# A change to a kernel

A Trainium2 kernel in raw Bass. Each change is traced through the code before it is run; then its result is given, and at the end why.

## The inputs

The reference program's inputs, by name, type and shape:

~~~text
x: float32 [8, 128, 512]
ctx_4096: float32 [8, 128, 512]
pos_BxS2: int32 [8, 128]
mask_BxSxS2_ik0: int32 [8, 128, 128]
mask_1x1xSxS2_ff0: float32 [1, 1, 128, 128]
mask_SxS2_bk0: bool [128, 128]
g_xattn: float32 [4]
g_ffn: float32 [4]
L0_xattn_Wq: float32 [512, 4096]
L0_xattn_Wk: float32 [512, 1024]
L0_xattn_Wv: float32 [512, 1024]
L0_xattn_Wo: float32 [4096, 512]
L0_ffn_base_W: float32 [512, 512]
L0_ffn_gate_W: float32 [28, 512]
L0_ffn_lora_A: float32 [28, 8, 512]
L0_ffn_lora_B: float32 [28, 512, 8]
L1_xattn_q_proj_w: float32 [4096, 512]
L1_xattn_k_proj_w: float32 [1024, 512]
L1_xattn_v_proj_w: float32 [1024, 512]
L1_xattn_o_proj_w: float32 [512, 4096]
L1_xattn_q_norm_w: float32 [128]
L1_xattn_k_norm_w: float32 [128]
L1_ffn_qweight: int32 [512, 512]
L1_ffn_scales: float32 [8192, 1]
L1_ffn_zeros: float32 [8192, 1]
L1_ffn_bias: float32 [512]
L2_xattn_w_q: float32 [512, 512]
L2_xattn_w_k: float32 [128, 512]
L2_xattn_w_v: float32 [128, 512]
L2_xattn_w_out: float32 [512, 512]
L2_ffn_gate_w: float32 [16, 512]
L2_ffn_w_gate_up: float32 [16, 256, 512]
L2_ffn_w_down: float32 [16, 512, 128]
L2_ffn_shared_w_gate_up: float32 [1024, 512]
L2_ffn_shared_w_down: float32 [512, 512]
L3_xattn_Wq: float32 [4096, 512]
L3_xattn_Wk: float32 [1024, 512]
L3_xattn_Wv: float32 [1024, 512]
L3_xattn_Wo: float32 [512, 4096]
L3_xattn_q_norm_w: float32 [128]
L3_xattn_k_norm_w: float32 [128]
L3_ffn_gate_w: float32 [8, 512]
L3_ffn_gate_b: float32 [8]
L3_ffn_expert_w: float32 [8, 512, 512]
L3_ffn_expert_b: float32 [8, 512]
~~~

## The kernel

This version passes the check below. Parts that the changes do not touch are left out, as marked.

~~~python
from collections import defaultdict
from contextlib import ExitStack
import numpy as np
import concourse.bass as bass
from concourse import mybir
F32 = mybir.dt.float32
F32R = mybir.dt.float32r
I32 = mybir.dt.int32
U8 = mybir.dt.uint8
I8 = mybir.dt.int8
ALU = mybir.AluOpType
ACT = mybir.ActivationFunctionType
AX = mybir.AxisListType.X
P = 128
NB = 8
T = NB * P
D = 512
CH = D // P
G = 8
R = 4
HG = R * P
PIECE = 1024
HALF = PIECE // 2
SLOTS = 9
RAWS = 2
EPS = 1e-5
MASKED = -1e9
FMIN = float(np.finfo(np.float32).min)
MAX_POS, THETA = 512, 10000.0
# ... lines 30 to 35 stand in the diff
LANDING = 0.4
FAR = -3.0e38
KINDS = ("rope", "norm", "plain", "norm")
class Signal:
    def __init__(self, sem, by=1):
        self.sem, self.by, self.made, self.numbers, self.counting = sem, by, 0, {}, True
    def of(self, key):
        return self.sem, self.by * (self.numbers.get(key, 0) if self.counting else self.numbers[key])
    def now(self, key):
        self.made += 1
        if self.counting:
            self.numbers[key] = self.made
        assert self.numbers[key] == self.made, key
        return self.sem, self.by
class Counting:
    def issue(self, *args, **more):
        return self
    wait_ge = then_inc = dma_start = indirect_dma_start = memset = matmul = transpose = activation = issue
    tensor_tensor = tensor_scalar = scalar_tensor_tensor = tensor_copy = tensor_reduce = reciprocal = issue
    bn_stats = bn_aggr = issue
class Schedule:
    def __init__(self, sublayers):
        self.events = defaultdict(list)
        self.steady = set()
        self.plan, self.landing, self.asked = [], [], 0
        self.items, self.slot_of, self.ready = [], {}, defaultdict(list)
        self.slot_free = [(s, None, -1) for s in range(SLOTS)]
# ... lines 63 to 69 stand in the diff
        self.events[i].append((order, len(self.events[i]), name, args, needs, frees))
    def need(self, rows, i, order, kind="float"):
        numbers = [self.asked + m for m in range(len(rows))]
        self.asked += len(rows)
        self.plan.extend((i, order, n, half, kind, row) for n, row in zip(numbers, rows)
                         for half in range(2 if kind in ("float", "quantised") else 1))
        return numbers
    def norm(self, i, stage, b, late=False):
# ... lines 78 to 80 left out
    def parts(self, i, order, name, b, count, **more):
        places = [(i, order)] + [(i + 1, later) for later in (6, 12, 22, 28, 34, 44, 48, 54, 61)]
        for part, (j, place) in enumerate(places[:count]):
# ... lines 84 to 87 left out
        units = [(g, b) for b in range(NB) for g in range(G)] if plain else [(g, b) for g in range(G) for b in range(NB)]
        self.first[layer], self.units[layer] = first, units
# ... lines 90 to 127 left out
        self.weights0 = low + out
# ... lines 129 to 135 left out
    def ffn1(self, done_at, _):
        self.weights1 = self.need(range(2), done_at[0] + 1, 67, "quantised")
        self.at(done_at[0], 1, "fill_pick")
        for b, i in enumerate(done_at):
            self.norm(i, "ffn1", b)
            self.at(i + 1, 67, "ffn1", b, needs=self.weights1,
                    frees=[(n, "ffn1", b, i + 1.7) for n in self.weights1] if b == NB - 1 else ())
        return [i + 2 for i in done_at]
    def ffn2(self, done_at, base):
# ... lines 145 to 147 left out
        first, experts = done_at[-1], SHARED_TILES + E2
        self.steps2 = [(e + j, half) for e in range(0, experts, 2) for half in range(2) for j in range(2)]
        for e in range(0, experts, 2):
            i, row = first + 2 * e, base + 3 * (e // 2)
            self.weights2.append(self.need([row], i, 74) + self.need([row + 1], i + 1, 74) + self.need([row + 2], i + 1, 75))
        for n, (e, half) in enumerate(self.steps2):
            up, down = self.weights2[e // 2][e % 2], self.weights2[e // 2][2]
            self.at(first + n, 74, "up", n, needs=[up], frees=[(up, "gate_up", (n, 1), first + n + 0.7)] if half else ())
# ... lines 156 to 180 stand in the diff
        first, row, done_at = 1, 0, [0] * NB
        for s in range(sublayers):
            layer = s // 2
            if s % 2 == 0:
                plain = KINDS[layer] == "plain"
                place = [b * G if plain else b for b in range(NB)]
                if s:
                    first = max(first + G * NB, *(done_at[b] + 1 - place[b] for b in range(NB)))
                for b in range(NB):
                    i = max(done_at[b], first + place[b] - 2) if s else first + place[b] - 1
                    self.norm(i, f"attn{layer}", b, plain and b > 1)
                done_at = self.attention(layer, first, row)
# ... lines 193 to 202 stand in the diff
            sources = 2 if kind == "quantised" else 1
            if self.raw_left < sources:
                return
            raws = [(self.raw_next + m) % RAWS for m in range(sources)]
# ... lines 207 to 219 left out
        item = self.landing[0]
# ... lines 221 to 243 left out
        end = max(self.events)
# ... lines 245 to 260 left out
def build(nc, io, out, sublayers=8):
    with ExitStack() as ctx:
        def sb(name, shape, dt=F32):
            return ctx.enter_context(nc.sbuf_tensor(name, shape, dt))
        def pb(name, width):
            return ctx.enter_context(nc.psum_tensor(name, [P, width], F32))
        signals = []
        def signal(name, by=1):
            signals.append(Signal(ctx.enter_context(nc.semaphore(name)), by))
            return signals[-1]
# ... lines 271 to 277 stand in the diff
        qT = [sb(f"qT_{k}", [P, HG], F32R) for k in "hl"]
        kT = [sb(f"kT_{k}", [P, P], F32R) for k in "hl"]
        v = [sb(f"v_{k}", [P, VSLOTS, P], F32R) for k in "hl"]
        spare = [sb(f"spare_{k}", [P, 2 * P], F32R) for k in "hl"]
        hsT = [m[0:HL // 2, :] for m in spare]
        vall = [m[:, 0:P] for m in spare]
        S = sb("S", [P, 2, HG])
        W = sb("W", [P, 2, HG])
# ... lines 286 to 293 stand in the diff
        xn = sb("xn", [P, 2, D])
        raw = sb("raw", [P, RAWS, HALF])
        routers = [sb(f"routers_{k}", [P, CH * (E2 + E3)], F32R) for k in "hl"]
        bias = sb("bias", [LO_ROW + E3 + 1, D], F32R)
        pick1 = spare[1][0:LO_ROW + E3 + 1, P:2 * P]
        choiceT = spare[0][0:LO_ROW + E3 + 1, P:2 * P]
        gates = sb("gates", [P, 8])
        comb = sb("comb", [P, NB, E2])
# ... lines 302 to 309 left out
        mv = sb("mv", [P, 2, 2])
        rstd = sb("rstd", [P, 2, 2])
        ss = sb("ss", [P, 8])
        rn = sb("rn", [P, 2, 8])
        nmx = sb("nmx", [P, 2, R])
        den = sb("den", [P, 2, R])
        rden = sb("rden", [P, 2, R])
# ... lines 317 to 323 stand in the diff
        B_sc = pb("B_sc", 512)
        B_pt = pb("B_pt", 512)
        B_oT = pb("B_oT", 512)
        B_out = pb("B_out", 512)
        qkv, qk_turned, scored, p_turned, pv, attn_out = (
# ... lines 329 to 338 stand in the diff
            signal(n) for n in ("const", "stat", "normed_x", "xnT_lo", "dequant", "v_lo", "summed", "normed", "roped_v",
                                "qT_lo", "kT_lo"))
        sc_read, masked, maxed, rden_done, pT_lo, oT_lo, x_add, mask2_made = (
            signal(n) for n in ("sc_read", "masked", "maxed", "rden", "pT_lo", "oT_lo", "x_add", "mask2"))
        route, low_read, low_gap, low_scaled, hsT_lo, pick_made, route_max, comb_made, silu, act_made, act_lo = (
# ... lines 344 to 362 stand in the diff
            return KINDS[layer], g, b, at % 2, at % VSLOTS
        def owner(layer, u):
            return (layer, u - u % G) if KINDS[layer] == "plain" else (layer, u)
        def scores_bank(kind, k):
            return (B_out, "out") if kind == "plain" and k else (B_sc, "sc")
        def halves(item):
            n, half, row = item["piece"], item["half"], item["row"]
            if item["kind"] in ("float", "quantised"):
                return [m[:, plan.slot_of[n], half * HALF:(half + 1) * HALF] for m in ring]
            if item["kind"] == "ctx":
                return [m[:, :, cols(row)] for m in ctxT]
            return [m[:, :] for m in routers]
        def landing_place(item):
# ... lines 376 to 384 stand in the diff
            read = {}
            def bank_free(*names):
                for name in names:
                    if name in read:
                        pe.wait_ge(*read[name])
            def piece(n):
                for i in plan.ready[n]:
                    pe.wait_ge(*piece_lo[plan.items[i]["engine"]].of(i))
                return tuple(m[:, plan.slot_of[n], :] for m in ring)
            def products(dst, pairs, more=()):
                steps = [s for (ah, al), (bh, bl) in pairs for s in ((ah, bh), (ah, bl), (al, bh))] + list(more)
                for n, (a, b) in enumerate(steps):
                    last = pe.matmul(dst, a, b, start=n == 0, stop=n == len(steps) - 1)
                return last
            def xn_cols(c, b):
                return tuple(m[:, c, cols(b)] for m in xnT)
            def ctx_cols(c, b):
                return tuple(m[:, c, cols(b)] for m in ctxT)
# ... lines 403 to 413 stand in the diff
                kind, g, b, k, vs = unit(layer, u)
                if kind == "plain" and g:
                    return
# ... lines 417 to 422 left out
                for i in plan.ready[plan.ctx[b]]:
                    pe.wait_ge(*piece_lo[plan.items[i]["engine"]].of(i))
# ... lines 425 to 534 left out
            def down(n):
# ... lines 536 to 539 left out
                for j in range(HB):
                    bank, name = banks2[j]
# ... lines 542 to 544 left out
            def route3(b, part):
# ... lines 546 to 548 left out
            def turn_choice(b):
                pe.wait_ge(*chosen.of(b))
                bank_free("pt")
                pe.transpose(B_pt[0:LO_ROW + E3 + 1, 0:P], choice, ident[:, :]).then_inc(*choice_turned.now(b))
                read["pt"] = choiceT_made.of(b)
            def add_bias(b):
                pe.wait_ge(*choiceT_made.of(b))
# ... lines 556 to 574 stand in the diff
        def scalar_program(act):
            v_reader, sq_reader, W_reader, qT_reader, oT_reader, pT_reader, spare_reader = {}, [], {}, [], [], [], []
            def copy(dst, src, scale=1.0):
                return act.activation(dst, src, ACT.Copy, scale=scale)
            def load_x(b):
                act.dma_start(X[:, b, :], io["x"][b]).then_inc(*x_in[b].now(0))
            def load_small(name, dst, src):
                act.dma_start(dst, src).then_inc(*small[name].now(0))
            def rows(vec):
# ... lines 584 to 711 left out
            def up(n):
                k = n % 2
                bank = (B_qkv, B_qkT)[k]
# ... lines 715 to 717 left out
                else:
                    act.wait_ge(*exped.of((2, len(plan.units[2]) - 1)))
                act.activation(S[:, k, :], bank[:, 0:512], ACT.Tanh, scale=0.5).then_inc(*tanh2.now(n))
# ... lines 721 to 724 left out
                copy(acts[k][0][:, :], S[:, k, :]).then_inc(*act_hi.now(n))
                reader[:] = [down_done.of((n, HB - 1))]
                W_reader[k] = [act_made.of(n)]
# ... lines 728 to 737 stand in the diff
        def vector_program(dve):
            S_reader = {}
            def sub(dst, a, b):
                return dve.tensor_tensor(dst, a, b, ALU.subtract)
# ... lines 742 to 744 left out
            def stepped(ins):
                ins.then_inc(*route.now(route.made))
            def prologue():
                dve.wait_ge(*small["mask0"].of(0))
# ... lines 749 to 760 left out
            def ln_stats(stage, b):
# ... lines 762 to 764 left out
                else:
                    dve.wait_ge(*x_in[b].of(0))
                if stat.made:
                    dve.wait_ge(stat.sem, stat.made)
                dve.bn_stats(st6[:, :], X[:, b, :]).then_inc(*stat.now(("part", stage, b)))
                dve.wait_ge(*stat.of(("part", stage, b)))
                if normed_x.made > 1:
                    dve.wait_ge(normed_x.sem, normed_x.made - 1)
                dve.bn_aggr(mv[:, k, :], st6[:, :]).then_inc(*stat.now((stage, b)))
            def ln_apply(stage, b):
                k = ln_place[stage, b]
# ... lines 776 to 782 stand in the diff
                sub(xnT[1][:, :, cols(b)], B_pt[:, :].rearrange("p (c t) -> p c t", c=CH), f32(xnT[0][:, :, cols(b)])
                    ).then_inc(*xnT_lo.now((stage, b)))
            def split(i):
                item = plan.items[i]
                src = landing_place(item)
                if item["kind"] == "quantised":
                    dve.wait_ge(*landed[item["raws"][0]].of(i))
                    dve.wait_ge(*landed[item["raws"][1]].of(i))
                    dve.tensor_tensor(src, src.bitcast(I32), raw[:, item["raws"][1], :], ALU.subtract
                                      ).then_inc(*dequant.now(("shift", i)))
                    dve.wait_ge(*dequant.of(("shift", i)))
                    dve.wait_ge(*scales_in.of(i))
                    dve.tensor_tensor(src, src, scales[item["half"]], ALU.mult).then_inc(*dequant.now(("scale", i)))
                if item["engine"] == "dve":
                    hi, lo = halves(item)
                    dve.wait_ge(*piece_hi.of(i))
                    sub(lo, src, f32(hi)).then_inc(*piece_lo["dve"].now(i))
            def project(layer, u):
# ... lines 801 to 899 left out
            def add_to_x(b, bank, factor, key):
                if b in x_last:
                    dve.wait_ge(*x_last[b])
                dve.scalar_tensor_tensor(out=X[:, b, :], in0=bank[:, :], scalar=factor, in1=X[:, b, :], op0=ALU.mult,
                                         op1=ALU.add).then_inc(*x_add.now(key))
                x_last[b] = x_add.of(key)
# ... lines 906 to 1044 left out
            def route3(b, part):
                if part == 0:
                    dve.wait_ge(*logits.of(("ffn3", b)))
                    dve.wait_ge(*small["gate_b"].of(0))
                    then()
                    dve.tensor_tensor(rt[:, 4, 0:E3], B_sc[:, 0:E3], gate_b[:, :], ALU.add).then_inc(*logits_read.now(b))
                    dve.wait_ge(*logits_read.of(b))
                    softmax("ffn3", b, rt[:, 1, 0:E3], rt[:, 4, 0:E3], E3)
                if part == 1:
                    first_max_a(r1[:, 3:4], rt[:, 1, 0:E3], E3)
                if part == 2:
# ... lines 1056 to 1063 stand in the diff
                    then()
                    dve.tensor_copy(choice[:, LO_ROW:LO_ROW + E3], rt[:, 2, 0:E3]).then_inc(*chosen.now(b))
            def turn_choice(b):
                dve.wait_ge(*choice_turned.of(b))
                if b:
                    dve.wait_ge(*biased.of(b - 1))
                dve.tensor_copy(choiceT, B_pt[0:LO_ROW + E3 + 1, 0:P]).then_inc(*choiceT_made.now(b))
# ... lines 1071 to 1088 stand in the diff
        def pool_program(pool):
            v_reader = {}
            def prologue():
                pool.memset(pw[:, :], -0.5).then_inc(*pw_made.now(0))
                pool.wait_ge(*small["pos"].of(0))
                for b in range(NB):
                    pool.indirect_dma_start(out=tables[:, b, :], out_offset=None, in_=io["rope"],
                                            in_offset=bass.IndirectOffsetOnAxis(ap=pos[:, b:b + 1], axis=0)
                                            ).then_inc(*rope_in[b].now(0))
                pool.wait_ge(*pw_made.of(0))
            def ln_stats(stage, b):
# ... lines 1100 to 1111 left out
            def project(layer, u):
# ... lines 1113 to 1130 left out
                else:
# ... lines 1132 to 1138 left out
                    pool.tensor_tensor(v[1][:, vs, :], f32(vall[1]), tables[:, g, :], ALU.mult
                                       ).then_inc(*v_group.now((layer, u)))
                if kind != "plain":
                    v_reader[vs] = pv.of((layer, u))
            def normalise_p(layer, u):
                k = unit(layer, u)[3]
                W3 = W[:, k, :].rearrange("p (r k) -> p r k", r=R)
# ... lines 1146 to 1153 stand in the diff
        def sync_program(sync):
            def raw_free(item, m):
                if item["before"][m] is None:
                    return
                before = plan.items[item["before"][m]]
                if before["kind"] == "quantised" and item["raws"][m] == before["raws"][1]:
                    sync.wait_ge(*dequant.of(("scale", before["id"])))
                else:
                    sync.wait_ge(*piece_lo[before["engine"]].of(before["id"]))
            def load(i):
                item = plan.items[i]
                kind, row, part = item["kind"], item["row"], cols(item["half"], HALF)
                k = item["raws"][0]
                raw_free(item, 0)
                if kind == "quantised":
# ... lines 1169 to 1174 left out
                    else:
                        sync.wait_ge(*roped_v.of((0, len(plan.units[0]) - 1)))
                    sync.dma_start(scales[item["half"]], io["scales"][row][:, part]).then_inc(*scales_in.now(i))
                elif kind == "routers":
                    sync.dma_start(raw[:, k, 0:CH * (E2 + E3)], io["routers"]).then_inc(*landed[k].now(i))
                elif kind == "ctx":
                    sync.dma_start(raw[:, k, :], io["ctxT"][row]).then_inc(*landed[k].now(i))
                else:
                    sync.dma_start(raw[:, k, :], io["pieces"][row][:, part]).then_inc(*landed[k].now(i))
            def fill_tables():
# ... lines 1185 to 1198 stand in the diff
        ln_place = {args: n % 2 for n, args in enumerate(args for name, args in plan.order if name == "ln_stats")}
        for program in (tensor_program, scalar_program, vector_program, pool_program, sync_program):
            program(Counting())
# ... lines 1202 to 1210 left out
def _chunks(w):
    return w.reshape(CH, P, -1).transpose(1, 0, 2)
def _two(w):
    return [w[:, 0:2].reshape(P, PIECE), w[:, 2:4].reshape(P, PIECE)]
# ... lines 1215 to 1231 left out
def _layout(i):
    pieces = _big(i["L0_xattn_Wq"], i["L0_xattn_Wk"], i["L0_xattn_Wv"], i["L0_xattn_Wo"])
# ... lines 1234 to 1245 left out
    gu += [w.T for w in i["L2_ffn_w_gate_up"]]
    dn = [sdn[:, k * P:(k + 1) * P].T for k in range(SHARED_TILES)] + [w.T for w in i["L2_ffn_w_down"]]
    for e in range(0, SHARED_TILES + E2, 2):
# ... lines 1249 to 1256 stand in the diff
    groups = np.arange(P) // hd
    def grouped(z):
# ... lines 1259 to 1264 stand in the diff
        "quant": np.stack(_two(_chunks(i["L1_ffn_qweight"].T))),
        "zeros": grouped(i["L1_ffn_zeros"]),
        "scales": grouped(i["L1_ffn_scales"]),
# ... lines 1268 to 1289 left out
    io = {n[3:]: nc.dram_tensor(n, a.shape, mybir.dt.from_np(a.dtype), kind="ExternalInput").ap() for n, a in arrays.items()}
# ... lines 1291 to 1295 left out
~~~

## The check

Each version is built for the chip and then run in the instruction-level simulator with its race detector on. The run must end, and the outputs must be finite and agree with the reference within bounds. A version can fail by a data race, a semaphore race, a deadlock, NaN or inf, wrong values, a read of memory that it has not written, or a refusal by the build. The simulator fills memory that was never written with NaN and refuses most reads of bytes that still belong to an earlier tile. The race detector takes semaphore waits and drains, with what follows from them, as order. Queue order serves between TensorE's matmuls and transposes, except in the row-tile case below; on another engine it does not order a compute instruction's write after an earlier compute instruction's read, whatever the distance. It also counts as data races, when nothing orders them, two engines on one PSUM bank and 32-partition quadrant, reads included; two matmuls from different row tiles of one tiling mode into one bank and quadrant; and two Pool instructions in which different Q7 cores both read or both write the same 16 partitions, the cores being counted from each operand's start partition. A wait on an engine's compute instruction covers its earlier compute instructions. Most reads of SBUF or PSUM bytes last written under another tensor's name are refused, padding included.

## Change 1, to the kernel above

~~~diff
--- before.py
+++ after.py
@@ -30,6 +30,9 @@
 E0, RANK, LORA_SCALE = 28, 8, 2.0
 E2, SHARED_TILES = 16, 4
 E3 = 8
+TILES3 = T // P + E3 - 1
+SLOT_ROWS = E3 * T + T
+CLEAR = 512
 LO_ROW = 32
 HL = E0 * RANK
 VSLOTS = 6
@@ -63,7 +66,7 @@
         self.raw_next, self.raw_left, self.raw_by = 0, RAWS, [None] * RAWS
         self.order = []
         self.first, self.units, self.five, self.tables = {}, {}, {}, {}
-        self.ctx, self.weights0, self.weights1, self.weights2, self.weights3 = {}, [], [], [], []
+        self.ctx, self.weights0, self.weights1, self.weights2 = {}, [], [], []
         self.lay_out(sublayers)
         self.run()
     def at(self, i, order, name, *args, needs=(), frees=()):
@@ -156,25 +159,26 @@
             self.at(first + n + 1, 75, "down", n, needs=[down],
                     frees=[(down, "down", (n, NB // 2 - 1), first + n + 1.7)] if half and e % 2 else ())
         return [first + len(self.steps2) - 1 + b for b in range(NB)]
-    def ffn3(self, done_at, base):
+    def ffn3(self, done_at, _):
         for b, i in enumerate(done_at):
             self.norm(i, "ffn3", b)
             self.parts(i + 1, 72, "route3", b, 4, needs=[self.routers])
+            self.at(i + 2, 62, "rank3", b)
             self.at(i + 3, 3, "turn_choice", b)
+            self.at(i + 2, 64, "slots3", b)
+            self.at(i + 3, 24, "scatter3", b)
             self.at(i + 3, 40, "add_bias", b)
         self.at(done_at[0], 1, "clear_choice")
-        first = max(done_at[b] + 2 - b for b in range(NB))
-        for e in range(0, E3, 2):
-            for j in range(2):
-                row = base + 2 * (e + j)
-                self.weights3.append(self.need([row, row + 1], first + e // 2 * NB, 74 + j))
-            for b in range(NB):
-                i = first + e // 2 * NB + b
-                for j in range(2):
-                    w = self.weights3[e + j]
-                    self.at(i, 74 + j, "expert", e + j, b, needs=w,
-                            frees=[(n, "ffn3", (e + j, b), i + 0.7) for n in w] if b == NB - 1 else ())
-        return [first + (E3 // 2 - 1) * NB + b for b in range(NB)]
+        first = done_at[-1] + 4
+        self.at(first, 0, "table3")
+        for t in range(TILES3):
+            self.at(first + 1 + max(0, t - 2), 10, "fetch3", t)
+            self.at(first + 1 + t, 15, "turn3", t)
+            self.at(first + 1 + t, 20, "split3", t)
+            self.at(first + 2 + t, 35, "tile3", t)
+        for b in range(NB):
+            self.at(first + TILES3 + 3, b, "collect3", b)
+        return [first + TILES3 + 3] * NB
     def lay_out(self, sublayers):
         self.ctx = {b: self.need([b], 1 + b, 70.5, "ctx")[0] for b in range(NB)}
         self.routers = self.need([0], 40, 0, "routers")[0]
@@ -193,10 +197,14 @@
                 row += 5 if plain else 5 * G
             else:
                 done_at = (self.ffn0, self.ffn1, self.ffn2, self.ffn3)[layer](done_at, row)
-                row += (4, 0, 3 * (SHARED_TILES + E2) // 2, 2 * E3)[layer]
+                row += (4, 0, 3 * (SHARED_TILES + E2) // 2, 0)[layer]
         self.plan.sort(key=lambda x: x[:4])
         for b in range(1, NB):
             self.at(max(0, b - 2), 1, "load_x", b)
+        if 3 in self.first:
+            for n in range(SLOT_ROWS // CLEAR):
+                self.at(self.first[1] + 8 + 2 * n, 47, "clear_slots", n)
+            self.at(self.first[3] + 8, 0, "fill_dispatch3")
     def fetch(self, now):
         while self.plan:
             _, _, n, half, kind, row = self.plan[0]
@@ -271,7 +279,6 @@
         plan = Schedule(sublayers)
         X = sb("X", [P, NB, D])
         xnT = [sb(f"xnT_{k}", [P, CH, T], F32R) for k in "hl"]
-        ctxT = [sb(f"ctxT_{k}", [P, CH, T], F32R) for k in "hl"]
         ring = [sb(f"ring_{k}", [P, SLOTS, PIECE], F32R) for k in "hl"]
         qk = sb("qk", [P, (R + 1) * P])
         sq = sb("sq", [P, (R + 1) * P])
@@ -286,8 +293,6 @@
         pT = [sb(f"pT_{k}", [P, HG], F32R) for k in "hl"]
         oT = [sb(f"oT_{k}", [P, HG], F32R) for k in "hl"]
         tables = sb("tables", [P, NB, P])
-        mask0 = [sb("mask0_keep", [P, NB, P], I8), sb("mask0_minus", [P, NB, P], I8)]
-        mask2 = mask0[0][:, :, :].rearrange("p b k -> p (b k)").bitcast(F32)[:, 0:P]
         mask13 = sb("mask13", [P, P])
         mask2u = sb("mask2u", [P, P], U8)
         ident = sb("ident", [P, P])
@@ -317,7 +322,40 @@
         rt = sb("rt", [P, 8, E0])
         r1 = sb("r1", [P, 16])
         hs = sb("hs", [P, 2, HL])
+        with ExitStack() as until_last_layer:
+            def early(name, shape, dt):
+                return until_last_layer.enter_context(nc.sbuf_tensor(name, shape, dt))
+            ctxT = [early(f"ctxT_{k}", [P, CH, T], F32R) for k in "hl"]
+            mask0 = [early("mask0_keep", [P, NB, P], I8), early("mask0_minus", [P, NB, P], I8)]
+            mask2 = mask0[0][:, :, :].rearrange("p b k -> p (b k)").bitcast(F32)[:, 0:P]
+        raw3 = sb("raw3", [P, 3, CH * D])
+        y3 = sb("y3", [P, 4, D])
+        before3, ones3 = sb("before3", [P, P], F32R), sb("ones3", [P, P], F32R)
+        onehot3, count3 = sb("onehot3", [P, NB, E3], F32R), sb("count3", [P, NB + 1, E3], F32R)
         choice = hs[:, 0, 0:LO_ROW + E3 + 1]
+        def f32(ap):
+            return ap.bitcast(F32)
+        def cols(n, width=P):
+            return slice(n * width, (n + 1) * width)
+        dispatch = tables[:, :, :].rearrange("p a n -> p (a n)")
+        def places(start, *shape, dt=F32):
+            size = int(np.prod(shape))
+            ap = dispatch[:, start:start + size].bitcast(dt) if dt != F32 else dispatch[:, start:start + size]
+            return ap.rearrange("p (a n) -> p a n", a=shape[0]) if len(shape) == 2 else ap
+        DISPATCH3 = 2 * P + 80 + 2 * TILES3 + 1
+        both3 = places(0, 2 * P)
+        region3, steps3, upto3 = places(256, E3), places(264, NB), places(272, E3, E3)
+        tile_rows3, lane3, tile_no3 = places(336, TILES3), places(351, 1), places(352, TILES3)
+        slot3, slot3_i = places(528, NB), places(536, NB, dt=I32)
+        y_row3, y_row3_i = places(544, NB), places(552, NB, dt=I32)
+        tiles3, end3, coef3, shift3 = places(560, E3), places(568, E3), places(576, E3), places(584, E3)
+        expert3, row3 = places(592, TILES3), places(608, TILES3)
+        weight3_i, row3_i = places(624, TILES3, dt=I32), places(640, TILES3, dt=I32)
+        work3, past3 = places(656, TILES3, E3), places(784, TILES3, E3 - 1)
+        rows3 = [m[:, k, :] for m in (S, W) for k in range(2)]
+        collected3 = [raw3[:, b // CH, cols(b % CH, D)] for b in range(NB)]
+        slots_x = nc.dram_tensor("slots_x", (SLOT_ROWS, D), F32).ap()
+        slots_y = nc.dram_tensor("slots_y", (TILES3 * P, D), F32).ap()
         scales = [tables[:, :, :].rearrange("p a n -> p (a n)")[:, h * HALF:(h + 1) * HALF] for h in range(2)]
         B_qkv = pb("B_qkv", 1024)
         B_qkT = pb("B_qkT", 1024)
@@ -329,10 +367,13 @@
             signal(n) for n in ("qkv", "qk_turned", "scored", "p_turned", "pv", "attn_out"))
         ln_turned, low_done, low_turned, ffn0_done, ffn1_done, logits, gate_up, down_done = (
             signal(n) for n in ("ln_turned", "low", "low_turned", "ffn0", "ffn1", "logits", "gate_up", "down"))
-        choice_turned, biased, ffn3_done = (signal(n) for n in ("choice_turned", "biased", "ffn3"))
+        choice_turned, biased, ranked, counted, rows_turned, tile_done = (
+            signal(n) for n in ("choice_turned", "biased", "ranked", "counted", "rows_turned", "tile_done"))
         tanhed, xnT_hi, piece_hi, v_hi, qk_copied, squared, qT_hi, kT_hi, exped, pT_hi, oT_hi = (
             signal(n) for n in ("tanhed", "xnT_hi", "piece_hi", "v_hi", "qk_copied", "squared", "qT_hi", "kT_hi", "exped",
                                 "pT_hi", "oT_hi"))
+        rows_hi, weight_hi = signal("rows_hi"), signal("weight_hi")
+        y_copied = {"act": signal("y_copied_act"), "dve": signal("y_copied_dve")}
         low_copied, gap_exp, route_exp, hsT_hi, tanh2, act_hi = (
             signal(n) for n in ("low_copied", "gap_exp", "route_exp", "hsT_hi", "tanh2", "act_hi"))
         const, stat, normed_x, xnT_lo, dequant, v_lo, summed, normed, roped_v, qT_lo, kT_lo = (
@@ -344,19 +385,22 @@
             signal(n) for n in ("route", "low_read", "low_gap", "low_scaled", "hsT_lo", "pick", "route_max", "comb", "silu",
                                 "act", "act_lo"))
         logits_read, chosen, choiceT_made = (signal(n) for n in ("logits_read", "chosen", "choiceT"))
+        onehot_made, slot_made, tabled, rows_lo = (signal(n) for n in ("onehot", "slot", "tabled", "rows_lo"))
+        weight_lo = {"dve": signal("weight_lo_dve"), "pool": signal("weight_lo_pool")}
         variance, rstd_done, mean_square, rms, roped, v_group, probs, pw_made = (
             signal(n) for n in ("variance", "rstd", "mean_square", "rms", "roped", "v_group", "probs", "pw"))
         piece_lo = {"dve": signal("piece_lo_dve"), "pool": signal("piece_lo_pool")}
         rope_in = [signal(f"rope{b}", 16) for b in range(NB)]
         landed = [signal(f"landed{k}", 16) for k in range(RAWS)]
+        cleared, dispatch_in, y_stored = signal("cleared", 16), signal("dispatch_in", 16), signal("y_stored", 16)
+        scattered = [signal(f"scattered{b}", 16) for b in range(4)]
+        rows_in = [signal(f"rows_in{k}", 16) for k in range(4)]
+        weight_in = [signal(f"weight_in{k}", 16) for k in range(3)]
+        y_in = [signal(f"y_in{b}", 16) for b in range(NB)]
         scales_in, cols_in, stored = signal("scales_in", 16), signal("cols_in", 16), signal("stored", 16)
         x_in = [signal(f"x_in{b}", 16) for b in range(NB)]
         small = {n: signal(f"{n}_in", 16) for n in ("ident", "g_xattn", "g_ffn", "pos", "mask0", "mask13", "mask2", "norm_w0",
                                                     "norm_w1", "norm_w2", "norm_w3", "groupmask", "gate_b", "rev", "bias")}
-        def f32(ap):
-            return ap.bitcast(F32)
-        def cols(n, width=P):
-            return slice(n * width, (n + 1) * width)
         def unit(layer, u):
             g, b = plan.units[layer][u]
             at = plan.first[layer] + u
@@ -376,9 +420,17 @@
             src = raw[:, item["raws"][0], 0:CH * (E2 + E3) if item["kind"] == "routers" else HALF]
             return src.rearrange("p (c t) -> p c t", c=CH) if item["kind"] == "ctx" else src
         freed_by = {"qkv": qkv, "attn_out": attn_out, "low": low_done, "ffn0": ffn0_done, "ffn1": ffn1_done,
-                    "gate_up": gate_up, "down": down_done, "ffn3": ffn3_done}
+                    "gate_up": gate_up, "down": down_done}
         banks2 = [(B_out, "out"), (B_sc, "sc"), (B_pt, "pt"), (B_oT, "oT")]
-        banks3 = [(B_out, "out"), (B_oT, "oT"), (B_qkv[:, 0:D], "qkv"), (B_qkv[:, D:2 * D], "qkv second")]
+        def normed_rows(stage, b):
+            if stage == "ffn3" and b % 4 > 1:
+                return raw[:, b % 2, :]
+            return xn[:, ln_place[stage, b], :]
+        turn_banks3, banks3 = [(B_pt, "pt"), (B_sc, "sc")], [(B_out, "out"), (B_oT, "oT")]
+        def y_by(t):
+            return ("act", "dve")[t % 2]
+        def weight3(t):
+            return [m[:, 2 * (t % 4):2 * (t % 4) + 2, :].rearrange("p s n -> p (s n)") for m in ring]
         acts = [pT, oT]
         HB, HH = NB // 2, HL // 2
         def tensor_program(pe):
@@ -403,11 +455,10 @@
             def two(w0, w1, c, width=D):
                 return tuple(m[:, cols(c % 2, width)] for m in (w0, w1)[c // 2])
             def ln_turn(stage, b):
-                k = ln_place[stage, b]
                 pe.wait_ge(*normed_x.of((stage, b)))
                 bank_free("pt")
                 for c in range(CH):
-                    t = pe.transpose(B_pt[:, cols(c)], xn[:, k, cols(c)], ident[:, :])
+                    t = pe.transpose(B_pt[:, cols(c)], normed_rows(stage, b)[:, cols(c)], ident[:, :])
                 t.then_inc(*ln_turned.now((stage, b)))
                 read["pt"] = xnT_lo.of((stage, b))
             def project(layer, u):
@@ -556,19 +607,41 @@
                 bank_free("oT")
                 pe.matmul(B_oT[:, :], choiceT, bias[:, :], start=True, stop=True).then_inc(*biased.now(b))
                 read["oT"] = x_add.of(("bias3", b))
-            def expert(e, b):
-                w0, w1 = (piece(n) for n in plan.weights3[e])
-                if e == 0 and b == 0 and "qkv" in read:
-                    read["qkv second"] = read["qkv"]
-                bank, name = banks3[(2 * b + e % 2) % 4]
+            def rank3(b):
+                pe.wait_ge(*onehot_made.of(b))
+                bank_free("sc")
+                pe.matmul(B_sc[:, 0:E3], before3[:, :], onehot3[:, b, :], start=True, stop=False)
+                pe.matmul(B_sc[:, 0:E3], ones3[:, :], count3[:, b, :], start=False, stop=True).then_inc(*ranked.now(b))
+                read["sc"] = slot_made.of(("read", b))
+            def table3():
+                pe.wait_ge(*onehot_made.of(("count", NB - 1)))
+                bank_free("oT")
+                pe.matmul(B_oT[:, 0:E3], ones3[:, :], count3[:, NB, :], start=True, stop=True).then_inc(*counted.now(0))
+                read["oT"] = tabled.of("steps")
+            def turn3(t):
+                bank, name = turn_banks3[t % 2]
+                pe.wait_ge(*rows_in[t % 4].of(t))
                 bank_free(name)
-                products(bank[:, :], [(xn_cols(c, b), two(w0, w1, c)) for c in range(CH)]).then_inc(*ffn3_done.now((e, b)))
-                read[name] = x_add.of(("ffn3", e, b))
+                for c in range(CH):
+                    n = pe.transpose(bank[:, cols(c)], rows3[t % 4][:, cols(c)], ident[:, :])
+                n.then_inc(*rows_turned.now(t))
+                read[name] = rows_lo.of(t)
+            def tile3(t):
+                bank, name = banks3[t % 2]
+                pe.wait_ge(*rows_lo.of(t))
+                for by in ("pool", "dve"):
+                    pe.wait_ge(*weight_lo[by].of(t))
+                bank_free(name)
+                w = weight3(t)
+                products(bank[:, :], [(xn_cols(c, t % NB), tuple(m[:, cols(c, D)] for m in w)) for c in range(CH)]
+                         ).then_inc(*tile_done.now(t))
+                read[name] = y_copied[y_by(t)].of(t)
             pe.wait_ge(*small["ident"].of(0))
             parts = {"ln_turn": ln_turn, "project": project, "turn_q": turn_q, "split_k": split_k, "scores": scores,
                      "turn_p": turn_p, "times_v": times_v, "attn_out": output, "low": low, "turn_low": turn_low,
                      "ffn0": ffn0, "ffn1": ffn1, "route2": route2, "up": up, "down": down, "route3": route3,
-                     "turn_choice": turn_choice, "add_bias": add_bias, "expert": expert}
+                     "turn_choice": turn_choice, "add_bias": add_bias, "rank3": rank3, "table3": table3, "turn3": turn3,
+                     "tile3": tile3}
             for name, args in plan.order:
                 if name in parts:
                     parts[name](*args)
@@ -728,10 +801,30 @@
             def route3(b, part):
                 if part == 0:
                     softmax("ffn3", b, E3, rt[:, 4, 0:E3])
+            def turn3(t):
+                act.wait_ge(*rows_turned.of(t))
+                if t >= NB:
+                    act.wait_ge(*tile_done.of(t - NB))
+                copy(xnT[0][:, :, cols(t % NB)], turn_banks3[t % 2][0][:, :].rearrange("p (c t) -> p c t", c=CH)
+                     ).then_inc(*rows_hi.now(t))
+            def split3(t):
+                act.wait_ge(*weight_in[t % 3].of(t))
+                if t > 3:
+                    act.wait_ge(*tile_done.of(t - 4))
+                for half in range(2):
+                    part = cols(half, 2 * D)
+                    copy(weight3(t)[0][:, part], raw3[:, t % 3, part]).then_inc(*weight_hi.now((t, half)))
+            def tile3(t):
+                if y_by(t) == "act":
+                    act.wait_ge(*tile_done.of(t))
+                    if t > 3:
+                        act.wait_ge(*y_stored.of(t - 4))
+                    copy(y3[:, t % 4, :], banks3[t % 2][0][:, :]).then_inc(*y_copied["act"].now(t))
             prologue()
             parts = {"load_x": load_x, "ln_turn": ln_turn, "split": split, "project": project, "turn_q": turn_q,
                      "split_k": split_k, "scores": scores, "exp": exp, "turn_p": turn_p, "times_v": times_v, "low": low,
-                     "turn_low": turn_low, "route2": route2, "up": up, "route3": route3}
+                     "turn_low": turn_low, "route2": route2, "up": up, "route3": route3, "turn3": turn3, "split3": split3,
+                     "tile3": tile3}
             for name, args in plan.order:
                 if name in parts:
                     parts[name](*args)
@@ -776,7 +869,12 @@
                 dve.wait_ge(*rstd_done.of((stage, b)))
                 if ln_turned.numbers and normed_x.made > 1:
                     dve.wait_ge(ln_turned.sem, normed_x.made - 1)
-                dve.tensor_scalar(xn[:, k, :], X[:, b, :], mv[:, k, 0:1], rstd[:, k, 1:2], ALU.subtract, ALU.mult
+                if stage == "ffn3" and b > 3:
+                    dve.wait_ge(*scattered[b % 4].of(b - 4))
+                elif stage == "ffn3" and b > 1:
+                    last = [item for item in plan.items if b % 2 in item["raws"]][-1]
+                    dve.wait_ge(*piece_lo[last["engine"]].of(last["id"]))
+                dve.tensor_scalar(normed_rows(stage, b), X[:, b, :], mv[:, k, 0:1], rstd[:, k, 1:2], ALU.subtract, ALU.mult
                                   ).then_inc(*normed_x.now((stage, b)))
             def ln_turn(stage, b):
                 dve.wait_ge(*xnT_hi.of((stage, b)))
@@ -1056,8 +1154,15 @@
                     first_max_b(rt[:, 2, 0:E3], E3)
                 if part == 3:
                     then()
-                    dve.tensor_scalar(comb[:, b, 0:E3], rt[:, 2, 0:E3], gates[:, 7:8], None, ALU.mult
-                                      ).then_inc(*comb_made.now(("ffn3", b)))
+                    if b == 0:
+                        dve.wait_ge(*dispatch_in.of(0))
+                        dve.tensor_copy(before3[:, :], both3[:, 0:P])
+                        dve.tensor_copy(ones3[:, :], both3[:, P:2 * P])
+                        dve.tensor_scalar(count3[:, 0, :], region3, 0.0, None, ALU.mult).then_inc(*onehot_made.now("zero"))
+                    dve.tensor_copy(onehot3[:, b, :], rt[:, 2, 0:E3]).then_inc(*onehot_made.now(b))
+                    dve.wait_ge(*onehot_made.of(b))
+                    dve.tensor_tensor(count3[:, b + 1, :], f32(count3[:, b, :]), f32(onehot3[:, b, :]), ALU.add
+                                      ).then_inc(*onehot_made.now(("count", b)))
                     if b:
                         dve.wait_ge(*choice_turned.of(b - 1))
                     stepped(dve.tensor_copy(choice[:, 0:E3], rt[:, 2, 0:E3]))
@@ -1071,18 +1176,86 @@
             def add_bias(b):
                 dve.wait_ge(*biased.of(b))
                 add_to_x(b, B_oT, gates[:, 7:8], ("bias3", b))
-            def expert(e, b):
-                dve.wait_ge(*ffn3_done.of((e, b)))
-                if e == 0:
-                    dve.wait_ge(*comb_made.of(("ffn3", b)))
-                add_to_x(b, banks3[(2 * b + e % 2) % 4][0], comb[:, b, e:e + 1], ("ffn3", e, b))
+            def slots3(b):
+                dve.wait_ge(*ranked.of(b))
+                if b:
+                    dve.wait_ge(*slot_made.of(("sum", b - 1)))
+                dve.tensor_tensor(work3[:, 0, :], B_sc[:, 0:E3], region3, ALU.add).then_inc(*slot_made.now(("read", b)))
+                dve.wait_ge(*slot_made.of(("read", b)))
+                dve.tensor_tensor(work3[:, 1, :], work3[:, 0, :], f32(onehot3[:, b, :]), ALU.mult
+                                  ).then_inc(*slot_made.now(("pick", b)))
+                dve.wait_ge(*slot_made.of(("pick", b)))
+                dve.tensor_reduce(slot3[:, b:b + 1], work3[:, 1, :], AX, ALU.add).then_inc(*slot_made.now(("sum", b)))
+                dve.wait_ge(*slot_made.of(("sum", b)))
+                dve.tensor_copy(slot3_i[:, b:b + 1], slot3[:, b:b + 1]).then_inc(*slot_made.now(b))
+            def table3():
+                def per_tile(ap, n):
+                    return ap.unsqueeze(1).to_broadcast([P, TILES3, n])
+                counts = work3[:, 0:E3, :]
+                dve.wait_ge(*counted.of(0))
+                dve.tensor_tensor(counts, B_oT[:, 0:E3].unsqueeze(2).to_broadcast([P, E3, NB]),
+                                  steps3.unsqueeze(1).to_broadcast([P, E3, NB]), ALU.is_gt).then_inc(*tabled.now("steps"))
+                dve.wait_ge(*tabled.of("steps"))
+                dve.tensor_reduce(tiles3, counts, AX, ALU.add).then_inc(*tabled.now("tiles"))
+                dve.wait_ge(*tabled.of("tiles"))
+                dve.tensor_tensor(counts, upto3, tiles3.unsqueeze(1).to_broadcast([P, E3, E3]), ALU.mult
+                                  ).then_inc(*tabled.now("upto"))
+                dve.tensor_scalar(coef3, tiles3, -float(P), float(T), ALU.mult, ALU.add).then_inc(*tabled.now("coef"))
+                dve.wait_ge(*tabled.of("upto"))
+                dve.tensor_reduce(end3, counts, AX, ALU.add).then_inc(*tabled.now("end"))
+                dve.wait_ge(*tabled.of("end"))
+                dve.tensor_tensor(past3, per_tile(end3[:, 0:E3 - 1], E3 - 1),
+                                  tile_no3.unsqueeze(2).to_broadcast([P, TILES3, E3 - 1]), ALU.is_le
+                                  ).then_inc(*tabled.now("past"))
+                dve.wait_ge(*tabled.of("past"))
+                dve.tensor_tensor(work3[:, :, 0:E3 - 1], past3, per_tile(coef3[:, 0:E3 - 1], E3 - 1), ALU.mult
+                                  ).then_inc(*tabled.now("jumps"))
+                dve.tensor_reduce(expert3, past3, AX, ALU.add).then_inc(*tabled.now("expert"))
+                dve.wait_ge(*tabled.of("jumps"))
+                dve.tensor_reduce(row3, work3[:, :, 0:E3 - 1], AX, ALU.add).then_inc(*tabled.now("jump"))
+                dve.wait_ge(*tabled.of("expert"))
+                dve.tensor_scalar(weight3_i, expert3, float(P), lane3, ALU.mult, ALU.add).then_inc(*tabled.now("weights"))
+                dve.wait_ge(*tabled.of("jump"))
+                dve.tensor_tensor(row3_i, row3, tile_rows3, ALU.add).then_inc(*tabled.now("rows"))
+                dve.tensor_tensor(shift3, end3, tiles3, ALU.subtract).then_inc(*tabled.now("start"))
+                dve.wait_ge(*tabled.of("start"))
+                dve.scalar_tensor_tensor(out=shift3, in0=shift3, scalar=float(P), in1=region3, op0=ALU.mult,
+                                         op1=ALU.subtract).then_inc(*tabled.now("shift"))
+                dve.wait_ge(*tabled.of("shift"))
+                dve.tensor_tensor(work3[:, 0:NB, :], f32(onehot3[:, :, :]), shift3.unsqueeze(1).to_broadcast([P, NB, E3]), ALU.mult
+                                  ).then_inc(*tabled.now("shifts"))
+                dve.wait_ge(*tabled.of("shifts"))
+                dve.tensor_reduce(y_row3, work3[:, 0:NB, :], AX, ALU.add).then_inc(*tabled.now("y"))
+                dve.wait_ge(*tabled.of("y"))
+                dve.tensor_tensor(y_row3_i, y_row3, slot3, ALU.add).then_inc(*tabled.now("y_rows"))
+            def turn3(t):
+                dve.wait_ge(*rows_hi.of(t))
+                sub(xnT[1][:, :, cols(t % NB)], turn_banks3[t % 2][0][:, :].rearrange("p (c t) -> p c t", c=CH),
+                    f32(xnT[0][:, :, cols(t % NB)])).then_inc(*rows_lo.now(t))
+            def split3(t):
+                hi, lo = weight3(t)
+                for half, width in ((0, 2 * D), (1, D)):
+                    part = slice(half * 2 * D, half * 2 * D + width)
+                    dve.wait_ge(*weight_hi.of((t, half)))
+                    ins = sub(lo[:, part], raw3[:, t % 3, part], f32(hi[:, part]))
+                ins.then_inc(*weight_lo["dve"].now(t))
+            def tile3(t):
+                if y_by(t) == "dve":
+                    dve.wait_ge(*tile_done.of(t))
+                    if t > 3:
+                        dve.wait_ge(*y_stored.of(t - 4))
+                    dve.tensor_copy(y3[:, t % 4, :], banks3[t % 2][0][:, :]).then_inc(*y_copied["dve"].now(t))
+            def collect3(b):
+                dve.wait_ge(*y_in[b].of(0))
+                add_to_x(b, collected3[b], gates[:, 7:8], ("ffn3", b))
             prologue()
             parts = {"ln_stats": ln_stats, "ln_apply": ln_apply, "ln_turn": ln_turn, "split": split, "project": project,
                      "normalise": normalise, "fill_tables": fill_tables, "turn_q": turn_q, "split_k": split_k, "mask": mask,
                      "probs": denominators, "turn_p": turn_p, "times_v": times_v, "attn_out": output, "low": low,
                      "turn_low": turn_low, "ffn0": ffn0, "fill_pick": fill_pick, "ffn1": ffn1, "route2": route2, "up": up,
                      "down": down, "clear_choice": clear_choice, "route3": route3, "turn_choice": turn_choice,
-                     "add_bias": add_bias, "expert": expert}
+                     "add_bias": add_bias, "slots3": slots3, "table3": table3, "turn3": turn3, "split3": split3,
+                     "tile3": tile3, "collect3": collect3}
             for name, args in plan.order:
                 if name in parts:
                     parts[name](*args)
@@ -1146,8 +1319,48 @@
                 pool.wait_ge(*rden_done.of((layer, u)))
                 pool.tensor_tensor(W3, W3, rden[:, k, :].unsqueeze(2).to_broadcast([P, R, P]), ALU.mult
                                    ).then_inc(*probs.now((layer, u)))
+            def scatter3(b):
+                pool.wait_ge(*slot_made.of(b))
+                pool.wait_ge(*normed_x.of(("ffn3", b)))
+                if b == 0:
+                    pool.wait_ge(*cleared.of(SLOT_ROWS // CLEAR - 1))
+                pool.indirect_dma_start(out=slots_x, out_offset=bass.IndirectOffsetOnAxis(ap=slot3_i[:, b:b + 1], axis=0),
+                                        in_=normed_rows("ffn3", b), in_offset=None).then_inc(*scattered[b % 4].now(b))
+            def fetch3(t):
+                if t == 0:
+                    pool.wait_ge(*tabled.of("rows"))
+                    for b in range(NB - 4, NB):
+                        pool.wait_ge(*scattered[b % 4].of(b))
+                    pool.wait_ge(*p_turned.of((3, len(plan.units[3]) - 1)))
+                    pool.wait_ge(*qkv.of((3, len(plan.units[3]) - 1)))
+                if t > 3:
+                    pool.wait_ge(*rows_turned.of(t - 4))
+                pool.indirect_dma_start(out=rows3[t % 4], out_offset=None, in_=slots_x,
+                                        in_offset=bass.IndirectOffsetOnAxis(ap=row3_i[:, t:t + 1], axis=0)
+                                        ).then_inc(*rows_in[t % 4].now(t))
+                if t > 2:
+                    pool.wait_ge(*weight_lo["dve"].of(t - 3))
+                    pool.wait_ge(*weight_lo["pool"].of(t - 3))
+                pool.indirect_dma_start(out=raw3[:, t % 3, :], out_offset=None, in_=io["experts"],
+                                        in_offset=bass.IndirectOffsetOnAxis(ap=weight3_i[:, t:t + 1], axis=0)
+                                        ).then_inc(*weight_in[t % 3].now(t))
+            def split3(t):
+                hi, lo = weight3(t)
+                pool.wait_ge(*weight_hi.of((t, 1)))
+                pool.tensor_tensor(lo[:, cols(3, D)], raw3[:, t % 3, cols(3, D)], f32(hi[:, cols(3, D)]), ALU.subtract
+                                   ).then_inc(*weight_lo["pool"].now(t))
+            def collect3(b):
+                if b == 0:
+                    pool.wait_ge(*y_stored.of(TILES3 - 1))
+                    pool.wait_ge(*tabled.of("y_rows"))
+                    pool.wait_ge(*weight_lo["dve"].of(TILES3 - 1))
+                    pool.wait_ge(*weight_lo["pool"].of(TILES3 - 1))
+                pool.indirect_dma_start(out=collected3[b], out_offset=None, in_=slots_y,
+                                        in_offset=bass.IndirectOffsetOnAxis(ap=y_row3_i[:, b:b + 1], axis=0)
+                                        ).then_inc(*y_in[b].now(0))
             prologue()
-            parts = {"ln_stats": ln_stats, "split": split, "project": project, "probs": normalise_p}
+            parts = {"ln_stats": ln_stats, "split": split, "project": project, "probs": normalise_p, "scatter3": scatter3,
+                     "fetch3": fetch3, "split3": split3, "collect3": collect3}
             for name, args in plan.order:
                 if name in parts:
                     parts[name](*args)
@@ -1185,14 +1398,23 @@
                 last = max(i["id"] for i in plan.items if i["kind"] == "quantised")
                 sync.wait_ge(*dequant.of(("scale", last)))
                 sync.dma_start(tables[:, :, :], io["groupcols"].partition_broadcast(P)).then_inc(*cols_in.now(0))
-            parts = {"load": load, "fill_tables": fill_tables}
+            def clear_slots(n):
+                sync.dma_start(slots_x[n * CLEAR:(n + 1) * CLEAR, :], io["zero"]).then_inc(*cleared.now(n))
+            def fill_dispatch3():
+                sync.wait_ge(*v_group.of((2, len(plan.units[2]) - 1)))
+                sync.dma_start(dispatch[:, 0:DISPATCH3], io["dispatch3"]).then_inc(*dispatch_in.now(0))
+            def tile3(t):
+                sync.wait_ge(*y_copied[y_by(t)].of(t))
+                sync.dma_start(slots_y[t * P:(t + 1) * P, :], y3[:, t % 4, :]).then_inc(*y_stored.now(t))
+            parts = {"load": load, "fill_tables": fill_tables, "clear_slots": clear_slots, "fill_dispatch3": fill_dispatch3,
+                     "tile3": tile3}
             for name, args in plan.order:
                 if name in parts:
                     parts[name](*args)
             for b in range(NB):
                 sync.wait_ge(*x_last[b])
                 sync.dma_start(out[b], X[:, b, :]).then_inc(*stored.now(b))
-            for done in (stored, *landed, scales_in, cols_in, *x_in, *small.values(), *rope_in):
+            for done in (stored, *landed, scales_in, cols_in, cleared, dispatch_in, y_stored, *scattered, *rows_in, *weight_in, *y_in, *x_in, *small.values(), *rope_in):
                 if done.made:
                     sync.wait_ge(done.sem, done.by * done.made)
         x_last = {}
@@ -1249,8 +1471,13 @@
         pieces += [_chunks(gu[e]).reshape(P, PIECE), _chunks(gu[e + 1]).reshape(P, PIECE),
                    np.concatenate([dn[e], dn[e + 1]], axis=1)]
     pieces += _big(*(i[f"L3_xattn_W{k}"].T for k in "qkvo"))
-    for w in i["L3_ffn_expert_w"]:
-        pieces += _two(_chunks(w.T))
+    def along(row):
+        return np.broadcast_to(np.asarray(row, np.float32).reshape(1, -1), (P, np.size(row)))
+    tiles, lane = np.arange(TILES3), np.arange(P)[:, None]
+    dispatch3 = np.concatenate([
+        np.triu(np.ones((P, P), np.float32), 1), np.ones((P, P), np.float32), along(T * np.arange(E3)),
+        along(P * np.arange(NB)), along(np.tril(np.ones((E3, E3)))), (P * tiles + lane).astype(np.float32),
+        lane.astype(np.float32), along(tiles)], axis=1)
     freq = (1.0 / THETA ** (np.arange(0, P, 2, dtype=np.float32) / np.float32(P))).astype(np.float32)
     angle = np.arange(MAX_POS, dtype=np.float32)[:, None] * freq[None, :]
     cos, sin = np.cos(angle), np.sin(angle)
@@ -1259,6 +1486,9 @@
         return np.stack(_two(_chunks(np.repeat(z.reshape(D, D // 32).T, 32, axis=0))))
     return {
         "pieces": np.stack(pieces),
+        "experts": np.stack([_chunks(w.T).reshape(P, CH * D) for w in i["L3_ffn_expert_w"]]).reshape(E3 * P, CH * D),
+        "dispatch3": dispatch3,
+        "zero": np.zeros((CLEAR, D), np.float32),
         "ctxT": i["ctx_4096"].reshape(NB, P, CH, P).transpose(0, 3, 2, 1).reshape(NB, P, HALF),
         "routers": np.concatenate([_chunks(i["L2_ffn_gate_w"].T).reshape(P, -1),
                                    _chunks(i["L3_ffn_gate_w"].T).reshape(P, -1)], axis=1),
~~~

### Trace

1. Diff in order.
 - Constants: `TILES3` = 15, `SLOT_ROWS` = 9216, `CLEAR` = 512.
 - Schedule: `expert` events go; `rank3`, `slots3`, `scatter3`, `table3`, `fetch3`, `turn3`, `split3`, `tile3`, `collect3`, `clear_slots`, `fill_dispatch3` come.
 - Memory: `ctxT`, `mask0`, `mask2` move to an inner ExitStack; `raw3`, `y3`, `before3`, `ones3`, `onehot3`, `count3` follow. `places` cuts up `tables`; DRAM gains `slots_x` and `slots_y`.
 - Semaphores: `ranked`, `counted`, `rows_*`, `weight_*`, `tabled`, `y_copied`, and for DMAs `cleared`, `dispatch_in`, `y_stored`, `scattered[4]`, `rows_in[4]`, `weight_in[3]`, `y_in[8]`.
 - PE: rank into `B_sc`, counts into `B_oT`, turns into `B_pt`/`B_sc`, products into `B_out`/`B_oT`.
 - ACT, DVE, Pool, sync: the matching halves. `ln_apply` for ffn3 uses `xn` and `raw`.
 - Host: `experts`, `dispatch3`, `zero`.

2. Space. Freed per partition: ctxT 2·4·1024·4 = 32768 B and mask0 2048 B, 34816 in all. New: raw3 24576, y3 8192, before3 and ones3 1024, onehot3 256, count3 288, 34336 in all. The overlay fits in what was freed, so it does not raise the total.

3. Are overlaid bytes read under a new name before a write? raw3 is written by the `fetch3` gather before ACT reads it. y3 is written by the `y_copied` copies before the store. before3 and ones3 are written in `route3` part 3 for b = 0, and count3 row 0 beside them. Order against old readers of ctxT: `fetch3(0)` waits `tabled.of("rows")`, which follows `counted`, a PE instruction later than the layer-3 products. Closed.

4. Dispatch table. Host widths 128+128+8+8+64+15+1+15 = 367; `DISPATCH3` = 256+80+30+1 = 367. Offsets 256, 264, 272, 336, 351, 352 agree. work3 ends at 776, past3 is 784 to 889, within 1024. `fill_dispatch3` waits for the last layer-2 `v_group`; other readers of `tables` in that layer lie in left-out lines.

5. Ranks. `before3` is strictly upper, so the product counts k < m in the block; `ones3` with count3[b] adds earlier blocks. PE waits `onehot_made.of(b)`, whose number is above ("count", b-1), so count3[b] is covered. `B_sc`: `read["sc"]` is the DVE read of slots, and the next `route3` comes later. Rows are distinct because rank is unique within an expert.

6. Table. For tile t of expert e, row = 128t + lane + Σ(1024 − 128·tiles) = 1024e + 128(t − start) + lane. For unused tiles, expert 7 with t − start at most 14 gives 7168 + 1792 + 127 = 9087, below 9216. The y row is slot + 128·start − region, below 1920. Each DVE step waits for its source, and `jumps` waits "past", numbered above "coef". work3 is reused only after its reduce was waited on. Values and order hold.

7. Scatter. Does `scattered[b % 4]` mix two DMAs? `ln_apply(4)` waits `scattered[0].of(0)` before writing the rows that scatter 4 sends, so one is in flight per semaphore. For b = 2, 3 the raw buffer waits for the last item's `piece_lo`. xn places differ by 4 in count, hence the same parity. `cleared` is waited on only at 16·18 = 288, its full total, so mixing cannot matter there.

8. Fetch. t = 0 waits for W and S readers through `p_turned` of layer 3, and for `qkv` of layer 3 as well. t = 4 waits `rows_turned.of(0)`, itself after rows_in[0] reached 16. Weights at t = 3 wait both `weight_lo` of tile 0, which follow `weight_in[0]`. One outstanding DMA per semaphore in both.

9. Ring and xnT. Tile 4 reuses slots 0 and 1; ACT waits `tile_done.of(0)` first. Tile 8 reuses xnT columns 0; ACT waits `tile_done.of(0)`. The low halves wait on `weight_hi` or `rows_hi`. Banks: the next turn waits `rows_lo.of(t-2)`, and the next product waits the matching `y_copied`. `tile3(1)` waits "steps" through `read["oT"]`. No engine pair meets in a bank.

10. Stores. Writer: `sync.dma_start(slots_y[t * P:(t + 1) * P, :], y3[:, t % 4, :]).then_inc(*y_stored.now(t))`. Its only preceding wait is `y_copied[y_by(t)].of(t)`. Reuse: `if t > 3: act.wait_ge(*y_stored.of(t - 4))`, likewise on DVE. All fifteen stores share one semaphore, by 16. Numbers: store 0 → 16, store 1 → 32, 2 → 48, 3 → 64.

11. Can another store meet the wait at t = 4? ACT waits ≥ 16. Store 1 is issued once DVE's y_copied(1) is up; nothing before it waits for store 0 to end. The same goes for stores 2 and 3, which need only tiles 2 and 3 done. Up to four may be in flight, and sixteen increments can be made of parts of stores 0 and 1. The Trainium skill's DMA page says completion is not FIFO per issuing engine and that two DMAs in flight on one semaphore let an intermediate wait pass early. Does the sync queue order them? By that page it does not.

12. Middle and last trips. t = 8 (ACT) waits 80 for store 4 while stores 5 to 7 may be open; t = 14 waits 176 while 11 to 13 may be. Each can be met by later increments. The consequence is `copy(y3[:, 0, :], ...)` overwriting bytes store 0 may still be reading. Pool's `y_stored.of(14)` = 240 is the full sum and is sound.

13. Collection. `y_in` has one semaphore per block, and raw3 is released by both `weight_lo` waits at tile 14. `gates[:, 7:8]` is also used by `add_bias(b)` after `route3(b+1)`, so it serves as a factor common to blocks; its writer is left out. No stronger suspicion there.

14. Forecast. Arithmetic, overlay and the other DMA semaphores hold. The fault is the shared `y_stored` with waits below its running total, present from tile 4 on every schedule, since no wait serialises the stores. The ambiguous wait is met before the data overlap it would allow, so a semaphore race is expected first.

Verdict before the run: it fails with a semaphore race (chance of passing: 10 in 100).

### Result

The version failed with a semaphore race.

~~~text
SemaphoreRace: Activation (I-28540) waits for semaphore $202 y_stored >= 16, which can be met by SP (I-40831) (incremented it to 16) and also by SP (I-40837) (incremented it to 64): on hardware the wait may pass after either.
~~~

## Trying a fix

Steps 10 to 12 found this: store 0 on SP (I-40831) brings y_stored ($202) to 16, and I-40837, which reaches 64, is unordered against Activation's wait (I-28540). Each store must follow its predecessor's completion; one wait on sync supplies that without new semaphores.

~~~diff
--- before.py
+++ after.py
@@ -1406,4 +1406,6 @@
             def tile3(t):
                 sync.wait_ge(*y_copied[y_by(t)].of(t))
+                if t:
+                    sync.wait_ge(*y_stored.of(t - 1))
                 sync.dma_start(slots_y[t * P:(t + 1) * P, :], y3[:, t % 4, :]).then_inc(*y_stored.now(t))
             parts = {"load": load, "fill_tables": fill_tables, "clear_slots": clear_slots, "fill_dispatch3": fill_dispatch3,
~~~

Store t is now issued only after the full 16·t, so every later increment follows those counted by any wait for store t − 4, and that wait can pass only after its own store. Store t − 1 is already issued on sync and waits for nothing later, so no cycle arises. Space and semaphore counts stay. The other slot semaphores have one DMA in flight, and cleared is awaited at its total; a hidden fault in the new tables or overlay remains the risk. Chance of passing: 82 in 100.

The patched version passed the check.

The run confirms that one store in flight cures the fault; the patched version was not run on a chip. It adds more order than needed: the overlap of up to four stores is given up. "Each store must follow its predecessor's completion" is too strong. Store t + 4 already follows a copy that waited for store t, so one semaphore per y3 slot would order enough, if Pool's `collect3` then waits for the last store on each of the four.

## Why change 1 failed

The rule comes from the Trainium skill's DMA page: SDMA engines finish independently, so a wait below the running total can pass early when the DMA it waits for and a later one are in flight together on one semaphore. Before the change, `add_to_x` took the expert products straight from PSUM, with no staging buffer to reuse, and the printed wait on `stored` was for its final total.

A chip can be harmed too: the faster SDMA engines' increments for stores 0 to 3 can fill the count while a slow one still reads slot 0, and the copy overwrites it (not run).

The trace in hindsight. Step 11, with the counts of step 10, decided it, and both hold. Recounted and found right: 34336 B against 34816 B, 367 table columns, row 9087, and waits of 80, 176 and 240.

Step 4 left the other readers of `tables` to unseen lines, and step 13 took `gates[:, 7:8]` as common to the blocks without its writer. Step 3 named the write of `before3` but gave no order against the old readers of the `mask0` bytes below it. The patched version keeps those lines, and the check raises nothing there. The trace named no second fault, and the run showed none.

To carry over. When a change rotates buffers under DMAs, count how many DMAs can be open on one semaphore at each reuse wait. A wait for less than the final total is sound if every increment that it does not count is ordered after the wait or after the increments that it counts; an increment ordered after neither can race with it.
